# A change to a kernel

A Trainium2 kernel in Tile for eight cores. Each change is traced through the code before it is run; then its result is given, and at the end why.

## The inputs

From the reference program:

~~~python
kernel_name = 'mk_conv_seq_d1_conv_nhwc768_a1ea62'
~~~

The reference program's inputs, by name, type and shape, before any split over the cores:

~~~text
x: bfloat16 [1, 48, 48, 768]
L0_conv_qkv_w: bfloat16 [768, 2304]
L0_conv_qkv_b: bfloat16 [2304]
L0_conv_proj_w: bfloat16 [768, 768]
L0_conv_proj_b: bfloat16 [768]
L0_conv_rel_pos_h: bfloat16 [95, 64]
L0_conv_rel_pos_w: bfloat16 [95, 64]
L0_conv_ln1_g: bfloat16 [768]
L0_conv_ln1_b: bfloat16 [768]
L0_conv_ln2_g: bfloat16 [768]
L0_conv_ln2_b: bfloat16 [768]
L0_conv_mlp_w1: bfloat16 [768, 3072]
L0_conv_mlp_b1: bfloat16 [3072]
L0_conv_mlp_w2: bfloat16 [3072, 768]
L0_conv_mlp_b2: bfloat16 [768]
~~~

## The kernel

This version passes the check below.

~~~python
from contextlib import ExitStack
import numpy as np
import ml_dtypes
import concourse.bass as bass
from concourse import mybir
BF = mybir.dt.bfloat16
F32 = mybir.dt.float32
AF = mybir.ActivationFunctionType
ALU = mybir.AluOpType
AX = mybir.AxisListType
P = 128
TOK = 288
NH = 12
C = 768
HID = 3072
NB = 96
SAFE = 70.0
GROUPS = [list(range(8))]
def input_shard_spec():
    return {"x": (None, ("core_a", "core_b", "hbm"), None, None)}
def _onehot():
    o = np.zeros((64, 18, 8, 16), np.float32)
    for t in range(18):
        for r in range(8):
            h = 6 * r + t // 3
            o[47 - h, t, r, :] = 1.0
    for j in range(16):
        o[48 + 15 - j, :, :, j] = 1.0
    return o.reshape(64, 18 * 128).astype(ml_dtypes.bfloat16)
def kernel(tc, ins, outs):
    nc = tc.nc
    I = {k.replace("L0_conv_", ""): v[(slice(None),) * len(v.shape)] for k, v in ins.items()}
    out_d = outs[0][:, :, :, :].flatten().rearrange("(n c) -> n c", c=C)
    x_d = I["x"].flatten().rearrange("(a p c) -> p a c", a=3, p=NB)
    oneh_d = nc.inline_tensor(_onehot(), name="onehot_keys")
    iden_d = nc.inline_tensor(np.eye(128, dtype=ml_dtypes.bfloat16), name="identity_bf16")
    st = ExitStack()
    cst = st.enter_context(tc.sbuf_pool(name="cst", bufs=1))
    print("sbuf remaining", nc.sbuf_bytes_remaining)
    ident = cst.tile([P, P], BF, name="ident")
    vecT = cst.tile([P, 72], F32, name="vecT")
    vecU = cst.tile([P, 42], F32, name="vecU")
    negh = cst.tile([P, 1], F32, name="negh")
    projw = cst.tile([P, 6, C], BF, name="projw")
    w1 = cst.tile([P, 6, HID], BF, name="w1")
    xb = cst.tile([NB, 3, C], F32, name="xb")
    attnT = cst.tile([P, 6, TOK], BF, name="attnT")
    elp = st.enter_context(tc.sbuf_pool(name="elp", bufs=1))
    offs = [0]
    def early(shape, name, dt=BF):
        n = int(np.prod(shape[1:])) * mybir.dt.size(dt)
        n = (n + 31) // 32 * 32
        t = elp.tile(shape, dt, name=name, offset=offs[0])
        offs[0] += n
        return t
    wqkv = early([P, 3, 3, 6, 256], "wqkv")
    xnT = early([P, 6, TOK], "xnT")
    kst = early([P, 6, TOK], "kst")
    xoff = offs[0]
    xsb = early([NB, 3, C], "xsb")
    pbb = early([NB, C], "pbb")
    vecr = early([30, P], "vecr")
    vecs = early([42, P], "vecs")
    relr = early([P, 2, 64], "relr")
    w2 = elp.tile([P, 24, C], BF, name="w2", offset=0)
    pleft1 = elp.tile([P, 18, 4, 32], BF, name="pleft1", offset=xoff)
    qh = elp.tile([P, 3, TOK], BF, name="qh", offset=36864)
    vh = elp.tile([P, 18, 65], BF, name="vh", offset=36864 + 1728)
    ats = ExitStack()
    atp = ats.enter_context(tc.sbuf_pool(name="atp", bufs=1))
    relT = atp.tile([P, 2, 192], BF, name="relT")
    qaug = atp.tile([P, NH, 3, TOK], BF, name="qaug")
    kaugs = atp.tile([P, 2, 18, P], BF, name="kaugs")
    kaug = [kaugs[:, i] for i in range(2)]
    kgs = atp.tile([P, 6, 8, TOK], BF, name="kgs")
    vst = [atp.tile([P, 3, 260], BF, name=f"vst{i}") for i in range(3)]
    vgs = atp.tile([P, 3, 18, 260], BF, name="vgs")
    attn = atp.tile([P, 2, C], BF, name="attn")
    attn3 = atp.tile([P, C], BF, name="attn3")
    pleft = [atp.tile([P, 18, 4, 32], BF, name="pleft"), pleft1]
    wk = ats.enter_context(tc.sbuf_pool(name="wkA", bufs=2))
    nc.vector.memset(w1[:, 0, 0:512], 0.0)
    nc.vector.memset(relT[:], 0.0)
    nc.vector.memset(qaug[64:128, :, 0, :], 0.0)
    for a in (0, 1, 2):
        (nc.scalar if a == 1 else nc.sync).dma_start(out=xsb[:, a, :], in_=x_d[:, a, :])
    nc.scalar.preload_act_table(AF.Exp)
    nc.sync.dma_start(out=ident[:], in_=iden_d[:, :])
    wq_d = I["qkv_w"].rearrange("(k p) n -> p k n", p=P)
    def load_w(g, s):
        return nc.sync.dma_start(out=wqkv[:, g, s], in_=wq_d[:, :, s * C + g * 256:s * C + g * 256 + 256])
    load_w(0, 1)
    pid = nc.gpsimd.partition_id()
    rows = [("ln1_g", 18, 6), ("ln1_b", 24, 6), ("qkv_b", 0, 18), ("ln2_g", 30, 6), ("ln2_b", 36, 6),
            ("mlp_b2", 42, 6), ("mlp_b1", 48, 24)]
    for n, r0, k in rows[:3]:
        nc.scalar.dma_start(out=vecr[r0:r0 + k, :], in_=I[n].rearrange("(r c) -> r c", c=P))
    nc.gpsimd.memset(relr[:], 0.0)
    nc.gpsimd.memset(negh[:], -0.5)
    nc.gpsimd.dma_start(out=relr[0:53, 0, :], in_=I["rel_pos_h"][bass.ds(pid * 6, 53), :])
    nc.gpsimd.dma_start(out=relr[0:95, 1, :], in_=I["rel_pos_w"][:, :])
    load_w(0, 0)
    load_w(0, 2)
    for i in range(2):
        nc.sync.dma_start(out=kaug[i][64:128], in_=oneh_d[:, :].rearrange("p (t c) -> p t c", c=P))
    nc.sync.dma_start(out=pbb[:], in_=I["proj_b"].partition_broadcast(NB))
    for w_ in (1, 0, 2):
        load_w(1, w_)
    for n, r0, k in rows[3:]:
        nc.sync.dma_start(out=vecs[r0 - 30:r0 - 30 + k, :], in_=I[n].rearrange("(r c) -> r c", c=P))
    def after(dma, ins_):
        tc.add_manual_dep(dma.ins, ins_.ins.name, mybir.DependencyInfo(mybir.DependencyClass.Sync, mybir.DependencyReason.DATA),
                          reason="load later")
    EN = mybir.EngineType
    ms = ExitStack()
    ms.enter_context(tc.manual_schedule(engines={EN.PE, EN.DVE, EN.Activation}))
    ps = ExitStack()
    psS = ps.enter_context(tc.psum_pool(name="psS", bufs=2))
    psV = ps.enter_context(tc.psum_pool(name="psV", bufs=2))
    psM = ps.enter_context(tc.psum_pool(name="psM", bufs=2))
    qn = [0]
    def bank(dt=F32):
        qn[0] += 1
        cols = 512 if dt == F32 else 1024
        if qn[0] % 2:
            return psM.tile([P, cols], dt, name="mm", tag="mm")
        return psV.tile([P, cols], dt, name="pv", tag="pv")
    wide = [True]
    def mmtile(dt=F32, cols=512):
        if wide[0]:
            return bank(dt)
        return psM.tile([P, cols], dt, name="mm", tag="mm")
    def layernorm_stats(src):
        stt = wk.tile([NB, 2, 6], F32, name="stt", tag="stt", bufs=3)
        mv = wk.tile([NB, 2], F32, name="mv", tag="mv", bufs=3)
        rstd = wk.tile([NB, 1], F32, name="rstd", tag="rstd", bufs=3)
        for i in range(2):
            nc.vector.bn_stats(stt[:, i, :], src[:, i * 384:(i + 1) * 384])
        nc.vector.bn_aggr(mv[:], stt[:].rearrange("p a b -> p (a b)"))
        nc.vector.tensor_scalar(mv[:, 1:2], mv[:, 1:2], 1e-5, None, ALU.add)
        nc.gpsimd.tensor_tensor(rstd[:], mv[:, 1:2], negh[0:NB], ALU.pow)
        return mv, rstd
    def layernorm_apply(src, st_, y=None):
        if y is None:
            y = wk.tile([NB, C], BF, name="lny", tag="lny", bufs=3)
        nc.vector.tensor_scalar(y[:], src, st_[0][:, 0:1], st_[1][:], ALU.subtract, ALU.mult)
        return y
    def warm(n, cols=512):
        pw = psM.tile([P, 512], F32, name="mm", tag="mm")
        for _ in range(n):
            nc.tensor.matmul(pw[:, 0:cols], w1[:, 0, 0:P], w1[:, 0, 0:cols], start=True, stop=True)
    warm(72, 64)
    warm(32, 128)
    xp = [psS.tile([P, 1024], F32, name="s", tag="s") for _ in range(2)]
    xpb = [t[:].bitcast(BF) for t in xp]
    def xslot(m):
        o = {0: 0, 1: TOK, 2: 2 * TOK, 3: 1024, 4: 0, 5: TOK}[m]
        return xpb[m // 4][:, o:o + TOK]
    junk = projw[0:NB, 3, :]
    sm = wk.tile([NB, 4], F32, name="sm")
    mv2 = wk.tile([NB, 2], F32, name="mv", tag="mv", bufs=3)
    rs2 = wk.tile([NB, 1], F32, name="rstd", tag="rstd", bufs=3)
    nc.scalar.activation(junk, xsb[:, 2, :], AF.Identity, accum_out=sm[:, 0:1])
    nc.scalar.activation(junk, xsb[:, 2, :], AF.Square, accum_out=sm[:, 1:2])
    lns = [layernorm_stats(xsb[:, a, :]) for a in range(2)]
    nc.vector.tensor_scalar(mv2[:, 0:1], sm[:, 0:1], 1.0 / C, None, ALU.mult)
    nc.vector.tensor_scalar(sm[:, 2:3], sm[:, 1:2], 1.0 / C, 1e-5, ALU.mult, ALU.add)
    ys = [layernorm_apply(xsb[:, 0, :], lns[0], projw[0:NB, 0, :])]
    nc.vector.scalar_tensor_tensor(sm[:, 3:4], mv2[:, 0:1], mv2[:, 0:1], sm[:, 2:3], ALU.mult, ALU.subtract)
    nc.vector.tensor_scalar(mv2[:, 1:2], sm[:, 3:4], -1.0, 1e-5, ALU.mult, ALU.max)
    nc.gpsimd.tensor_tensor(rs2[:], mv2[:, 1:2], negh[0:NB], ALU.pow)
    lns.append((mv2, rs2))
    ys += [layernorm_apply(xsb[:, a, :], lns[a], projw[0:NB, a, :]) for a in (1, 2)]
    for a in range(3):
        for m in range(6):
            nc.tensor.transpose(xslot(m)[:, a * NB:(a + 1) * NB], ys[a][:, m * P:(m + 1) * P], ident[0:NB, 0:NB])
        if a == 1:
            pt0 = mmtile(BF, 1024)
            nc.tensor.transpose(pt0[:, 0:30], vecr[:], ident[0:30, 0:30])
            nc.vector.tensor_copy(vecT[:, 0:30], pt0[:, 0:30])
    pt = mmtile(BF, 1024)
    for i in range(2):
        nc.tensor.transpose(pt[0:64, i * P:(i + 1) * P], relr[:, i, :], ident[:])
    for m in (0, 4, 1, 5, 2, 3):
        if m < 4:
            nc.vector.tensor_scalar(xnT[:, m, :], xslot(m), vecT[:, 18 + m:19 + m], vecT[:, 24 + m:25 + m], ALU.mult, ALU.add)
        else:
            nc.scalar.activation(xnT[:, m, :], xslot(m), AF.Identity, bias=vecT[:, 24 + m:25 + m], scale=vecT[:, 18 + m:19 + m])
    for i in range(2):
        nc.scalar.copy(relT[0:64, i, 64 - 64 * i:192 - 64 * i], pt[0:64, i * P:(i + 1) * P])
    for g in range(3):
        nc.gpsimd.memset(vst[g][:].rearrange("p a (h c) -> p a h c", c=65)[:, :, :, 64:65], 1.0)
    zsel = wk.tile([P, 2], BF, name="zsel", bufs=1)
    sst = wk.tile([P, 4], F32, name="sst", bufs=1)
    kall = wk.tile([P, 8], F32, name="kall", bufs=1)
    flag = wk.tile([1, 1], mybir.dt.int32, name="flag", bufs=1)
    sstb = wk.tile([P, 4], BF, name="sstb", bufs=1)
    smx = wk.tile([4, 1], BF, name="smx", bufs=1)
    mx = wk.tile([1, 4], F32, name="mx", bufs=1)
    ones = wk.tile([1, P], BF, name="ones", bufs=1)
    rjunk = wk.tile([P, 64], BF, name="rjunk", bufs=1)
    half = wk.tile([P, 4], F32, name="half", bufs=1)
    nc.gpsimd.memset(zsel[:], 0.0)
    nc.gpsimd.memset(zsel[0:64, 0:1], 1.0)
    nc.gpsimd.memset(zsel[64:128, 1:2], 1.0)
    nc.gpsimd.memset(sst[:], 0.0)
    nc.gpsimd.memset(ones[:], 1.0)
    nc.gpsimd.memset(half[:], 0.5)
    sq = wqkv[:, 0].rearrange("p a b c -> p (a b c)")[:, 0:12 * TOK].rearrange("p (s m t) -> p s m t", s=2, t=TOK)
    def square(g, n):
        if n < 2:
            q2 = qaug[0:64, 4 * g + n:4 * g + n + 3:2, 0, :]
            nc.vector.tensor_tensor(sq[64 * n:64 * n + 64, 0, 2 * g:2 * g + 2, :], q2, q2, ALU.mult)
        else:
            k2 = kst[:, 2 * g:2 * g + 2, :]
            nc.vector.tensor_tensor(sq[:, 1, 2 * g:2 * g + 2, :], k2, k2, ALU.mult)
    def table_norm(i_):
        nc.scalar.activation(rjunk[:], relr[:, i_, :], AF.Square, accum_out=sst[:, 2 + i_:3 + i_])
    nmx = wk.tile([P, 6], F32, name="nmx", bufs=1)
    def norm_mm(s_, j0):
        pn = mmtile()
        for j in range(2):
            for b, q0 in enumerate((0, 128, 160)):
                o = j * 6 + b * 2
                nc.tensor.matmul(pn[:, o:o + 2], sq[:, s_, j0 + j, q0:q0 + P], zsel[:], start=True, stop=True)
        nc.vector.tensor_reduce(nmx[:, 3 * s_ + j0 // 2:3 * s_ + j0 // 2 + 1], pn[:, 0:12], AX.X, ALU.max)
    def norms():
        nc.vector.tensor_reduce(sst[:, 0:2], nmx[:].rearrange("p (s c) -> p s c", s=2), AX.X, ALU.max)
        kx = wk.tile([P, 1], F32, name="kx", bufs=1)
        nc.gpsimd.tensor_copy(kx[:], sst[:, 1:2])
        n = cc.remote_dma_broadcast_einops(kall[:], kx[:], remote_sem=cc.sems[7], repeat="R p f -> S p (R f)")
        cc.wait_inc(cc.sems[7], n, acquire=[kall[:]])
    def norm_max1():
        nc.vector.tensor_reduce(sst[:, 1:2], kall[:], AX.X, ALU.max)
        nc.vector.tensor_copy(sstb[:], sst[:])
    def norm_max2():
        pt = mmtile(BF, 1024)
        nc.tensor.transpose(pt[0:4, 0:P], sstb[:], ident[:])
        nc.vector.tensor_reduce(smx[:], pt[0:4, 0:P], AX.X, ALU.max)
    def norm_max3():
        pt = mmtile(BF, 1024)
        nc.tensor.transpose(pt[0:1, 0:4], smx[:], ident[0:4, 0:4])
        nc.vector.tensor_copy(mx[:], pt[0:1, 0:4])
        nc.gpsimd.tensor_tensor(mx[:], mx[:], half[0:1], ALU.pow)
        nc.gpsimd.tensor_tensor(mx[:, 1:2], mx[:, 1:2], mx[:, 2:3], ALU.add)
        nc.gpsimd.tensor_tensor(mx[:, 1:2], mx[:, 1:2], mx[:, 3:4], ALU.add)
        nc.gpsimd.tensor_tensor(mx[:, 0:1], mx[:, 0:1], mx[:, 1:2], ALU.mult)
        nc.gpsimd.tensor_scalar(flag[:], mx[:, 0:1], SAFE, None, ALU.is_gt)
    cs = ExitStack()
    cc = cs.enter_context(tc.collective(replica_groups=GROUPS, sems=8,
                                        shared_outs=[kgs[:, p] for p in range(6)] + [vgs[:, g] for g in range(3)] + [kall[:]]))
    sK = {0: cc.sems[0], 1: cc.sems[1], 2: cc.sems[2], 3: cc.sems[2], 4: cc.sems[6], 5: cc.sems[3]}
    sV = [cc.sems[4], cc.sems[5], cc.sems[6]]
    def k_pair(p, pk=None, ks=range(6)):
        g, o = p // 2, (p % 2) * P
        pk = pk or mmtile()
        for k in ks:
            nc.tensor.matmul(pk[:, 0:TOK], wqkv[:, g, 1, k, o:o + P], xnT[:, k, :], start=k == 0, stop=k == 5)
        if 5 not in ks:
            return pk
        nc.vector.tensor_scalar(kst[:, p, :], pk[:, 0:TOK], vecT[:, 6 + p:7 + p], 0.125, ALU.add, ALU.mult)
        return cc.remote_dma_broadcast_einops(kgs[:, p], kst[:, p, :], remote_sem=sK[p], repeat="R p f -> S p R f")
    def q_pair(p):
        g, o = p // 2, (p % 2) * P
        pq = mmtile()
        for k in (0, 4, 1, 2, 5, 3):
            nc.tensor.matmul(pq[:, 0:TOK], wqkv[:, g, 0, k, o:o + P], xnT[:, k, :], start=k == 0, stop=k == 3)
        for e in range(2):
            src = pq[64 * e:64 * e + 64, 0:TOK]
            b = vecT[64 * e:64 * e + 64, p:p + 1]
            if p == 1:
                nc.scalar.activation(qaug[0:64, 2 * p + e, 0, :], src, AF.Identity, bias=b)
            else:
                nc.vector.tensor_scalar(qaug[0:64, 2 * p + e, 0, :], src, b, None, ALU.add)
    def rel_w(h0, nh, rst):
        qv = qaug[0:112, h0:h0 + nh, 0, :]
        wn = 64 // nh
        def width(w0):
            pr = mmtile()
            for w in range(w0, w0 + wn):
                o = (w - w0) * nh * 6
                nc.tensor.matmul(pr[:, o:o + nh * 6], relT[0:112, 1, w:w + P], qv[:, :, w::48], start=True, stop=True)
            dst = rst.rearrange("p h (r w) -> p h r w", w=48)[:, :, :, w0:w0 + wn]
            src = pr[0:48, 0:384].rearrange("p (w h r) -> p h r w", h=nh, r=6)
            (nc.scalar.copy if h0 == 0 and w0 == 16 else nc.vector.tensor_copy)(dst, src)
            if w0 + wn == 48:
                for u in range(3):
                    (nc.gpsimd if h0 == 0 and u == 1 else nc.sync).dma_start(out=qaug[112:128, h0:h0 + nh, u, :], in_=rst[32 - 16 * u:48 - 16 * u])
        return [lambda w0=w0: width(w0) for w0 in range(0, 48, wn)]
    def rel_h(h0, nh=4):
        qv = qaug[0:112, h0:h0 + nh, 0, :]
        def height(r0):
            pr = mmtile()
            for r in range(r0, r0 + 2):
                o = (r - r0) * nh * 48
                nc.tensor.matmul(pr[:, o:o + nh * 48], relT[0:112, 0, r:r + P], qv[:, :, r * 48:(r + 1) * 48], start=True, stop=True)
            dst = qaug[64:112, h0:h0 + nh, 0, r0 * 48:(r0 + 2) * 48].rearrange("p h (r w) -> p h r w", w=48)
            src = pr[64:112, 0:nh * 96].rearrange("p (r h w) -> p h r w", h=nh, w=48)
            (nc.scalar.copy if h0 == 0 and r0 != 2 else nc.vector.tensor_copy)(dst, src)
        return [lambda r0=r0: height(r0) for r0 in (0, 2, 4)]
    def version(h):
        nc.vector.tensor_copy(qaug[0:112, h, 1:3, :], qaug[0:112, h, 0:1, :].to_broadcast([112, 2, TOK]))
    vlast = [None] * 3
    def v_piece(g, a, pv=None, ks=range(6)):
        pv = pv or mmtile()
        if a == 2:
            for k in ks:
                for c in range(4):
                    nc.tensor.matmul(pv[32 * c:32 * c + 32, 0:64], xnT[:, k, 256:288], wqkv[:, g, 2, k, c * 64:c * 64 + 64],
                                     start=k == 0, stop=k == 5, skip_group_check=True)
            for c in range(4):
                vlast[g] = (nc.scalar.copy if g == 0 and c % 2 == 0 else nc.vector.tensor_copy)(
                    vst[g][0:32, 2, c * 65:c * 65 + 64], pv[32 * c:32 * c + 32, 0:64])
            return
        for k in ks:
            nc.tensor.matmul(pv[:, 0:256], xnT[:, k, a * P:(a + 1) * P], wqkv[:, g, 2, k, :], start=k == 0, stop=k == 5)
        if 5 not in ks:
            return pv
        vlast[g] = (nc.scalar.copy if g == 0 else nc.vector.tensor_copy)(vst[g][:, a, :].rearrange("p (h c) -> p h c", c=65)[:, :, 0:64],
                                         pv[:, 0:256].rearrange("p (h c) -> p h c", c=64))
    def v_send(g):
        n = 0
        for a, t in enumerate((8, 8, 2)):
            n += cc.remote_dma_broadcast_einops(vgs[:, g, a * 8:a * 8 + t, :], vst[g][0:t * 16, a, :], remote_sem=sV[g],
                                                repeat="R (t j) c -> S (R j) t c", sizes=dict(t=t, j=16))
        if g < 2:
            cc.wait_inc(sV[g], n, acquire=[vgs[:, g]])
        else:
            cc.wait_inc(sV[g], n + kincs[4], acquire=[vgs[:, g], kgs[:, 4]])
    def kwait(ps_, incs):
        cc.wait_inc(sK[ps_[0]], sum(incs), acquire=[kgs[:, p] for p in ps_])
    def reorder(h):
        ka = kaug[h % 2]
        src = kgs[64 * (h % 2):64 * (h % 2) + 64, h // 2].rearrange("p R (t j) -> p t R j", j=16)
        for i in range(3):
            nc.vector.tensor_copy(ka[0:64, 6 * i:6 * i + 6, :].rearrange("p t (R j) -> p t R j", j=16), src[:, 6 * i:6 * i + 6])
    pvs, ptiles, stiles = {}, {}, {}
    def score(i):
        h, r = divmod(i, 6)
        ka = kaug[h % 2]
        s = stiles[i] = psS.tile([P, 1024], F32, name="s", tag="s")
        for u in range(3):
            for hf in range(2):
                i6 = 2 * u + hf
                o = (i6 // 3) * 512 + (i6 % 3) * 144
                nc.tensor.matmul(s[:, o:o + 144], ka[:, 3 * r + u, :], qaug[:, h, u, hf * 144:hf * 144 + 144], start=True, stop=True)
    def expo(i):
        s = stiles.pop(i)
        p = ptiles[i] = wk.tile([P, 3, TOK], BF, name="p", tag="p", bufs=4)
        return nc.scalar.activation(p[:].rearrange("p a b -> p (a b)").rearrange("p (b c) -> p b c", b=2),
                                    s[:].rearrange("p (b c) -> p b c", b=2)[:, :, 0:432], AF.Exp)
    def pvmm(i):
        h, r = divmod(i, 6)
        if r == 0:
            pvs[h] = psV.tile([P, 512], F32, name="pv", tag="pv")
        pv, p = pvs[h], ptiles.pop(i)
        hg, ho = h // 4, (h % 4) * 65
        nc.vector.tensor_copy(pleft[hg % 2][:, 3 * r:3 * r + 3, h % 4, :], p[:, :, 256:288])
        for u in range(3):
            for n in range(2):
                nc.tensor.matmul(pv[:, n * 65:n * 65 + 65], p[:, u, n * 128:n * 128 + 128], vgs[:, hg, 3 * r + u, ho:ho + 65],
                                 start=(r == 0 and u == 0 and n == 0), stop=(r == 5 and u == 2 and n == 1), skip_group_check=True)
        if r == 5:
            pv3 = pv[:, 0:130].rearrange("p (i c) -> p i c", c=65)
            rc = wk.tile([P, 2, 1], F32, name="rc", tag="rc")
            nc.vector.reciprocal(rc[:], pv3[:, :, 64:65])
            nc.vector.tensor_tensor(attn[:, :, h * 64:h * 64 + 64], pv3[:, :, 0:64], rc[:].to_broadcast([P, 2, 64]), ALU.mult)
    attnl = {}
    def left_mm(g, pl=None, ts=range(18)):
        if pl is None:
            pl = mmtile() if g < 2 else psV.tile([P, 512], F32, name="pv", tag="pv")
        for t in ts:
            for c in range(4):
                nc.tensor.matmul(pl[32 * c:32 * c + 32, 0:65], pleft[g % 2][:, t, c, :], vgs[:, g, t, c * 65:c * 65 + 65],
                                 start=t == 0, stop=t == 17, skip_group_check=True)
        if 17 not in ts:
            return pl
        rl = wk.tile([P, 1], F32, name="rl", tag="rl")
        al = attnl[g] = wk.tile([P, 2, 64], BF, name="al", tag="al")
        nc.vector.reciprocal(rl[:], pl[:, 64:65])
        for e in range(2):
            nc.vector.tensor_scalar(al[:, e, :], pl[:, 0:64], rl[:], None, ALU.mult)
    def left_tr(g):
        pt = mmtile(BF, 1024) if g < 2 else psV.tile([P, 1024], BF, name="pv", tag="pv")
        nc.tensor.transpose(pt[:, 0:P], attnl.pop(g)[:].rearrange("p a b -> p (a b)"), ident[:])
        for m in (2 * g, 2 * g + 1):
            for e in range(2):
                q = slice(64 * e, 64 * e + 64)
                o = 32 * (2 * (m - 2 * g) + e)
                if g < 2:
                    nc.vector.tensor_scalar(attnT[q, m, 256:288], pt[q, o:o + 32], vecT[q, 12 + m:13 + m], None, ALU.add)
                else:
                    nc.scalar.activation(attnT[q, m, 256:288], pt[q, o:o + 32], AF.Identity, bias=vecT[q, 12 + m:13 + m])
    def attn_tr(m):
        pt = mmtile(BF, 1024) if m < 5 else psV.tile([P, 1024], BF, name="pv", tag="pv")
        for i in range(2):
            nc.tensor.transpose(pt[:, i * P:(i + 1) * P], attn[:, i, m * P:(m + 1) * P], ident[:])
        nc.vector.tensor_scalar(attnT[:, m, 0:256], pt[:, 0:256], vecT[:, 12 + m:13 + m], None, ALU.add)
    pps = {}
    def proj_mm(a, ks):
        if a not in pps:
            if a == 0:
                pps[a] = [psM.tile([P, 512], F32, name="mm", tag="mm") for _ in range(2)]
            else:
                t = psS.tile([P, 1024], F32, name="s", tag="s")
                pps[a] = [t[:, 0:512], t[:, 512:1024]]
        for k in ks:
            for n in range(2):
                nc.tensor.matmul(pps[a][n][0:NB, 0:384], attnT[:, k, a * NB:(a + 1) * NB], projw[:, k, n * 384:(n + 1) * 384],
                                 start=k == 0, stop=k == 5, skip_group_check=a < 2)
    def exact_attention():
        flat = pleft[0][:].rearrange("p t c q -> p (t c q)")
        macc = flat[:, 0:6 * TOK].bitcast(F32).rearrange("p (a b) -> p a b", a=3)
        nm = flat[0:1, 6 * TOK:8 * TOK].rearrange("p (a b) -> p a b", a=2)
        oacc = wk.tile([P, 3, 65], F32, name="oacc", bufs=1)
        mf = flat[:, 0:6 * TOK].bitcast(F32).rearrange("p (b c) -> p b c", b=2)
        s_ = psS.tile([P, 1024], F32, name="s", tag="s")
        def scores(e, r, shift):
            for i6 in range(6):
                u, hf = divmod(i6, 2)
                o = (i6 // 3) * 512 + (i6 % 3) * 144
                nc.tensor.matmul(s_[:, o:o + 144], kaugs[:].rearrange("p e t c -> p (e t c)")[:, bass.ds(e * 2304 + r * 384 + u * 128, 128)],
                                 qh[:, u, hf * 144:hf * 144 + 144],
                                 start=i6 % 3 == 0, stop=not shift and i6 % 3 == 2, skip_group_check=True)
            for i6 in range(6 if shift else 0):
                hf = i6 % 2
                o = (i6 // 3) * 512 + (i6 % 3) * 144
                for part in range(2):
                    nc.tensor.matmul(s_[:, o:o + 144], ones[:], nm[:, part, hf * 144:hf * 144 + 144],
                                     start=False, stop=part == 1 and i6 % 3 == 2, skip_group_check=True)
            return s_[:].rearrange("p (b c) -> p b c", b=2)[:, :, 0:432]
        def head(g, pp, e):
            pr = g * 2 + pp
            nc.vector.tensor_copy(qh[:].rearrange("p a b -> p (a b)"),
                                  qaug[:].rearrange("p h a b -> p (h a b)")[:, bass.ds(pr * (6 * TOK) + e * 3 * TOK, 3 * TOK)])
            nc.vector.tensor_copy(vh[:].rearrange("p (o t) c -> p o t c", o=1), vgs[:, bass.ds(g, 1), :, bass.ds(pp * 130 + e * 65, 65)])
            nc.vector.memset(macc, -3.0e38)
            nc.vector.memset(oacc[:], 0.0)
            with tc.For_i(0, 6) as r:
                nc.vector.tensor_tensor(mf, mf, scores(e, r, False), ALU.max)
            nc.vector.tensor_tensor(macc[:, 0, :], macc[:, 0, :], macc[:, 1, :], ALU.max)
            nc.vector.tensor_tensor(macc[:, 0, :], macc[:, 0, :], macc[:, 2, :], ALU.max)
            nc.gpsimd.partition_all_reduce(macc[:, 1, :], macc[:, 0, :], P, bass.bass_isa.ReduceOp.max)
            nc.vector.tensor_scalar(nm[:, 0, :], macc[0:1, 1, :], -1.0, None, ALU.mult)
            nc.vector.tensor_tensor(macc[0:1, 2, :], macc[0:1, 1, :], nm[:, 0, :], ALU.add)
            nc.vector.tensor_scalar(nm[:, 1, :], macc[0:1, 2, :], -1.0, None, ALU.mult)
            with tc.For_i(0, 6) as r:
                s3 = scores(e, r, True)
                p = wk.tile([P, 3, TOK], BF, name="p", tag="p", bufs=4)
                nc.scalar.activation(p[:].rearrange("p a b -> p (a b)").rearrange("p (b c) -> p b c", b=2), s3, AF.Exp)
                pv = psV.tile([P, 512], F32, name="pv", tag="pv")
                for u in range(3):
                    for n, q0 in enumerate((0, 128, 160)):
                        nc.tensor.matmul(pv[:, n * 65:n * 65 + 65], p[:, u, q0:q0 + 128],
                                         vh[:].rearrange("p t c -> p (t c)")[:, bass.ds(r * 195 + u * 65, 65)],
                                         start=u + n == 0, stop=u == 2 and n == 2, skip_group_check=True)
                nc.vector.tensor_tensor(oacc[:], oacc[:], pv[:, 0:195].rearrange("p (i c) -> p i c", c=65), ALU.add)
            rc = wk.tile([P, 3, 1], F32, name="rc", tag="rc")
            nc.vector.reciprocal(rc[:], oacc[:, :, 64:65])
            for i_ in range(3):
                dst = attn[:, i_, bass.ds(pr * 128 + e * 64, 64)] if i_ < 2 else attn3[:, bass.ds(pr * 128 + e * 64, 64)]
                nc.vector.tensor_scalar(dst, oacc[:, i_, 0:64], rc[:, i_, :], None, ALU.mult)
        with tc.For_i(0, 3) as g:
            with tc.For_i(0, 2) as pp:
                for e in range(2):
                    nc.vector.tensor_copy(kaugs[0:64, e].rearrange("p t (R j) -> p t R j", j=16),
                                          kgs[64 * e:64 * e + 64, bass.ds(g * 2 + pp, 1)].rearrange("p o R (t j) -> p (o t) R j", j=16))
                with tc.For_i(0, 2) as e:
                    head(g, pp, e)
        with tc.For_i(0, 6) as m:
            pt = psV.tile([P, 1024], BF, name="pv", tag="pv")
            for i in range(2):
                nc.tensor.transpose(pt[:, i * P:(i + 1) * P], attn[:, i, bass.ds(m * P, P)], ident[:])
            nc.tensor.transpose(pt[:, 256:384], attn3[:, bass.ds(m * P, P)], ident[:])
            aT = attnT[:].rearrange("p m t -> p (m t)")
            nc.vector.tensor_scalar(aT[:, bass.ds(m * TOK, 256)], pt[:, 0:256], vecT[:, bass.ds(m + 12, 1)], None, ALU.add)
            nc.vector.tensor_scalar(aT[:, bass.ds(m * TOK + 256, 32)], pt[:, 352:384], vecT[:, bass.ds(m + 12, 1)], None, ALU.add)
    kincs = {}
    def k_last(p, pk=None, ks=range(6)):
        kincs[p] = k_pair(p, pk, ks)
        if 5 not in ks:
            return kincs[p]
        if p < 2:
            kwait([p], [kincs[p]])
        elif p == 5:
            kwait([p], [kincs[p]])
        elif p == 3:
            kwait([p - 1, p], [kincs[p - 1], kincs[p]])
    def both(*fs):
        def run():
            for f in fs:
                f()
        return run
    def kl(p):
        return lambda: k_last(p)
    def ql(p):
        return lambda: q_pair(p)
    def vl(h):
        return lambda: version(h)
    def in_parts(f, *args):
        box = []
        return [lambda: box.append(f(*args, ks=(0, 1))),
                lambda: f(*args, box[0], (2, 3)),
                lambda: f(*args, box[0], (4, 5))]
    def v_work(g):
        return [lambda a=a: v_piece(g, a) for a in range(2)] + [lambda: (v_piece(g, 2), v_send(g))]
    for f in [ql(0), ql(1), kl(0)] + rel_w(0, 4, w1[0:48, 1, 0:4 * TOK].rearrange("p (h t) -> p h t", h=4)) + rel_h(0):
        f()
    version(0)
    reorder(0)
    for h in (1, 2, 3):
        version(h)
    for f in v_work(0):
        f()
    for s in (1, 0, 2):
        after(load_w(2, s), vlast[0])
    ptv = mmtile(BF, 1024)
    nc.tensor.transpose(ptv[:, 0:42], vecs[:], ident[0:42, 0:42])
    nc.vector.tensor_copy(vecU[:], ptv[:, 0:42])
    wide[0] = False
    rst = w1[0:48, 2, 0:8 * TOK].rearrange("p (h t) -> p h t", h=8)
    vw = v_work(1)
    fill = [kl(1), kl(2), kl(3), ql(2), ql(3), ql(4), ql(5), vw[0]] + rel_w(4, 8, rst) + rel_h(4)
    fill += [both(vw[1], vl(4), vl(5)), both(vw[2], vl(6), vl(7))]
    for n in range(3):
        fill[n + 1] = both(fill[n + 1], lambda n=n: square(0, n), (lambda n=n: table_norm(n)) if n < 2 else (lambda: None))
    score(0)
    score(1)
    for i in range(72):
        e = expo(i)
        if i == 2:
            for a in range(3):
                after(nc.gpsimd.tensor_tensor(xb[:, a, :], xsb[:, a, :], pbb[:], ALU.add), e)
        if i == 18:
            after(nc.sync.dma_start(out=projw[:], in_=I["proj_w"].rearrange("(k p) n -> p k n", p=P)), e)
        if 21 <= i < 39 and i % 3 == 0:
            k = i // 3 - 7
            after(nc.sync.dma_start(out=w1[:, k, :], in_=I["mlp_w1"][k * P:(k + 1) * P, :]), e)
        if i == 19:
            assert not fill, len(fill)
            def left_parts(g):
                box = []
                return [lambda: box.append(left_mm(g, None, range(6))),
                        lambda: left_mm(g, box[0], range(6, 12)),
                        lambda: left_mm(g, box[0], range(12, 18))]
            def nop():
                pass
            fill = in_parts(k_last, 4) + in_parts(v_piece, 2, 0) + in_parts(v_piece, 2, 1)
            fill += [lambda: (v_piece(2, 2), v_send(2))]
            for n in range(3):
                fill[2 * n] = both(fill[2 * n], lambda n=n: square(1, n))
            fill += left_parts(0)
            k5 = in_parts(k_last, 5)
            fill += [both(f, vv) for f, vv in zip(rel_h(8, 2), (lambda: square(2, 0), nop, both(vl(8), vl(9))))]
            fill += [k5[0], nop, k5[1], nop, k5[2]]
            fill += [both(f, vv) for f, vv in zip(rel_h(10, 2), (lambda: square(2, 1), lambda: square(2, 2), both(vl(10), vl(11))))]
            fill += [lambda s_=s_, j0=j0: norm_mm(s_, j0) for s_ in range(2) for j0 in (0, 2, 4)] + [norms]
            assert 19 + len(fill) >= 48
            fill += left_parts(1)
            fill += [lambda: attn_tr(0), norm_max1, lambda: attn_tr(1), norm_max2, lambda: attn_tr(2), norm_max3, lambda: attn_tr(3),
                     lambda: left_tr(0), lambda: attn_tr(4), lambda: left_tr(1)]
            print("fill ends at", 19 + len(fill))
        if fill:
            fill.pop(0)()
            if i == 0:
                fill.pop(0)()
        if i == 69:
            unsafe = nc.values_load(flag[0:1, 0:1], min_val=0, max_val=1)
        if i % 6 == 0 and i < 66:
            reorder(i // 6 + 1)
        if i + 2 < 72:
            score(i + 2)
        if i in (63, 65, 67, 69, 71):
            proj_mm(0, [(i - 63) // 2])
        pvmm(i)
    assert not fill
    w2_d = I["mlp_w2"]
    for k in range(6):
        nc.sync.dma_start(out=w2[:, 4 * k:4 * k + 4, :], in_=w2_d[k * 512:(k + 1) * 512, :].rearrange("(a p) n -> p a n", p=P))
    cs.close()
    left_mm(2)
    attn_tr(5)
    proj_mm(1, range(2))
    left_tr(2)
    proj_mm(0, [5])
    with tc.If(unsafe > 0):
        exact_attention()
        proj_mm(0, range(6))
        proj_mm(1, range(2))
    ats.close()
    tl = st.enter_context(tc.sbuf_pool(name="tl", bufs=1, reuse_waits="tile"))
    wk = st.enter_context(tc.sbuf_pool(name="wkB", bufs=2, reuse_waits="tile"))
    x1 = tl.tile([NB, 3, C], F32, name="x1")
    xn2T = tl.tile([P, 6, 3, NB], BF, name="xn2T")
    hT = tl.tile([P, 24, 3, NB], BF, name="hT")
    yst = tl.tile([NB, 3, C], BF, name="yst")
    og = [tl.tile([NB, 8, C], BF, name="og0"), None, None]
    og[1] = tl.tile([NB, 8, C], BF, name="og1")
    og[2] = tl.tile([NB, 8, C], BF, name="og2")
    fs = ExitStack()
    fc = fs.enter_context(tc.collective(replica_groups=GROUPS, sems=8, shared_outs=[o[:] for o in og]))
    def resid(a):
        for n in range(2):
            c = slice(n * 384, (n + 1) * 384)
            nc.vector.tensor_tensor(x1[:, a, c], pps[a][n][0:NB, 0:384], xb[:, a, c], ALU.add)
    def ln2_tr(a, y):
        if a == 0:
            pts = [bank(BF) for _ in range(2)]
        else:
            t = psS.tile([P, 1024], F32, name="s", tag="s")[:].bitcast(BF)
            pts = [t[:, 0:1024], t[:, 1024:2048]]
        for m in range(6):
            nc.tensor.transpose(pts[m // 4][:, (m % 4) * NB:(m % 4 + 1) * NB], y[:, m * P:(m + 1) * P], ident[0:NB, 0:NB])
        for m in (0, 4, 1, 5, 2, 3):
            s = pts[m // 4][:, (m % 4) * NB:(m % 4 + 1) * NB]
            if m < 4 or a > 0:
                nc.vector.tensor_scalar(xn2T[:, m, a, :], s, vecU[:, m:m + 1], vecU[:, 6 + m:7 + m], ALU.mult, ALU.add)
            else:
                nc.scalar.activation(xn2T[:, m, a, :], s, AF.Identity, bias=vecU[:, 6 + m:7 + m], scale=vecU[:, m:m + 1])
    def mlp1(a, bs=range(24)):
        for b in bs:
            pm = bank()
            for k in (0, 4, 1, 5, 2, 3):
                nc.tensor.matmul(pm[:, 0:NB], w1[:, k, b * P:(b + 1) * P], xn2T[:, k, a, :], start=k == 0, stop=k == 3)
            nc.scalar.activation(hT[:, b, a, :], pm[:, 0:NB], AF.Gelu, bias=vecU[:, 18 + b:19 + b])
    def mlp2_mm(a, m, mid=None):
        pm = bank()
        for k in range(24):
            if k == 12 and mid is not None:
                mid()
            nc.tensor.matmul(pm[:, 0:NB], w2[:, k, m * P:(m + 1) * P], hT[:, k, a, :], start=k == 0, stop=k == 23)
        yT = wk.tile([P, NB], BF, name="yT", tag="yT")
        nc.vector.tensor_scalar(yT[:], pm[:, 0:NB], vecU[:, 12 + m:13 + m], None, ALU.add)
        return yT
    def mlp2_tr(a, m, yT):
        pt = bank(BF)
        nc.tensor.transpose(pt[0:NB, 0:P], yT[:], ident[:])
        nc.vector.tensor_tensor(yst[:, a, m * P:(m + 1) * P], pt[0:NB, 0:P], x1[:, a, m * P:(m + 1) * P], ALU.add)
    out_v = out_d.rearrange("(R a p) c -> a p R c", a=3, p=NB)
    def send(a, c0, c1, sem):
        n = fc.remote_dma_broadcast_einops(og[a][:, :, c0:c1], yst[:, a, c0:c1], remote_sem=fc.sems[sem], repeat="R p f -> S p R f")
        fc.wait_inc(fc.sems[sem], n, acquire=[og[a][:, :, c0:c1]])
    def store(a, c0, c1):
        nc.sync.dma_start(out=out_v[a][:, :, c0:c1], in_=og[a][:, :, c0:c1])
    def mlp2(a, first=None):
        prev = None
        for m in range(6):
            def done(m=m, prev=prev):
                if m > 0:
                    mlp2_tr(a, m - 1, prev)
                if a == 2 and m in (2, 4, 5):
                    c0 = {2: 0, 4: 2, 5: 4}[m]
                    send(a, c0 * P, m * P, {2: 2, 4: 3, 5: 4}[m])
                    if m < 5:
                        store(a, c0 * P, m * P)
            prev = first if m == 0 and first is not None else mlp2_mm(a, m, done)
        def last():
            mlp2_tr(a, 5, prev)
            if a < 2:
                send(a, 0, C, a)
                store(a, 0, C)
            else:
                send(a, 5 * P, C, 5)
                store(a, 4 * P, C)
        return last
    resid(0)
    l0 = layernorm_stats(x1[:, 0, :])
    y0 = layernorm_apply(x1[:, 0, :], l0)
    proj_mm(1, range(2, 6))
    proj_mm(2, range(4))
    nc.scalar.preload_act_table(AF.Gelu)
    ln2_tr(0, y0)
    proj_mm(2, (4, 5))
    resid(1)
    l1 = layernorm_stats(x1[:, 1, :])
    y1 = layernorm_apply(x1[:, 1, :], l1)
    mlp1(0, range(0, 15))
    ln2_tr(1, y1)
    resid(2)
    l2 = layernorm_stats(x1[:, 2, :])
    y2 = layernorm_apply(x1[:, 2, :], l2)
    mlp1(0, range(15, 24))
    mlp1(1, range(0, 12))
    ln2_tr(2, y2)
    mlp1(1, range(12, 24))
    last = mlp2(0)
    y0T = mlp2_mm(1, 0, last)
    last = mlp2(1, y0T)
    mlp1(2, range(0, 2))
    last()
    mlp1(2, range(2, 24))
    mlp2(2)()
    fs.close()
    ms.close()
    ps.close()
    st.close()
~~~

## The check

Each version is built for the chip and then run in the instruction-level simulator with its race detector on. The run must end, and the outputs must be finite and agree with the reference within bounds. A version can fail by a data race, a semaphore race, a deadlock, NaN or inf, wrong values, a read of memory that it has not written, or a refusal by the build. The simulator fills memory that was never written with NaN and refuses most reads of bytes that still belong to an earlier tile. Tile gives a tile its slot at its first write; tiles of one tag take their slots in the order in which the code first writes them, while other ready work may be reordered; a deadlock over slots is found when the kernel is built. The race detector takes semaphore waits and drains, with what follows from them, as order. Queue order serves between TensorE's matmuls and transposes, except in the row-tile case below; on another engine it does not order a compute instruction's write after an earlier compute instruction's read, whatever the distance. It also counts as data races, when nothing orders them, two engines on one PSUM bank and 32-partition quadrant, reads included; two matmuls from different row tiles of one tiling mode into one bank and quadrant; and two Pool instructions in which different Q7 cores both read or both write the same 16 partitions, the cores being counted from each operand's start partition. A wait on an engine's compute instruction covers its earlier compute instructions. Most reads of SBUF or PSUM bytes last written under another tensor's name are refused, padding included.

## Change 1, to the kernel above

~~~diff
--- before.py
+++ after.py
@@ -44,6 +44,8 @@
     projw = cst.tile([P, 6, C], BF, name="projw")
     w1 = cst.tile([P, 6, HID], BF, name="w1")
     xb = cst.tile([NB, 3, C], F32, name="xb")
+    ln2s = [cst.tile([NB, n], F32, name=f"ln2s{n}") for n in (12, 2, 1)]
+    ln2s[0] = ln2s[0][:].rearrange("p (a b) -> p a b", a=2)
     attnT = cst.tile([P, 6, TOK], BF, name="attnT")
     elp = st.enter_context(tc.sbuf_pool(name="elp", bufs=1))
     offs = [0]
@@ -64,8 +66,7 @@
     relr = early([P, 2, 64], "relr")
     w2 = elp.tile([P, 24, C], BF, name="w2", offset=0)
     pleft1 = elp.tile([P, 18, 4, 32], BF, name="pleft1", offset=xoff)
-    qh = elp.tile([P, 3, TOK], BF, name="qh", offset=36864)
-    vh = elp.tile([P, 18, 65], BF, name="vh", offset=36864 + 1728)
+    x10 = elp.tile([NB, C], F32, name="x10", offset=36864)
     ats = ExitStack()
     atp = ats.enter_context(tc.sbuf_pool(name="atp", bufs=1))
     relT = atp.tile([P, 2, 192], BF, name="relT")
@@ -73,7 +74,11 @@
     kaugs = atp.tile([P, 2, 18, P], BF, name="kaugs")
     kaug = [kaugs[:, i] for i in range(2)]
     kgs = atp.tile([P, 6, 8, TOK], BF, name="kgs")
-    vst = [atp.tile([P, 3, 260], BF, name=f"vst{i}") for i in range(3)]
+    vsts = atp.tile([P, 3, 3, 260], BF, name="vsts")
+    vst = [vsts[:, i] for i in range(3)]
+    spare = vsts[:].rearrange("p g a c -> p (g a c)")
+    vh = spare[:, 0:1170].rearrange("p (t c) -> p t c", c=65)
+    qh = spare[:, 1170:2034].rearrange("p (a b) -> p a b", a=3)
     vgs = atp.tile([P, 3, 18, 260], BF, name="vgs")
     attn = atp.tile([P, 2, C], BF, name="attn")
     attn3 = atp.tile([P, C], BF, name="attn3")
@@ -130,13 +135,13 @@
         if wide[0]:
             return bank(dt)
         return psM.tile([P, cols], dt, name="mm", tag="mm")
-    def layernorm_stats(src):
-        stt = wk.tile([NB, 2, 6], F32, name="stt", tag="stt", bufs=3)
-        mv = wk.tile([NB, 2], F32, name="mv", tag="mv", bufs=3)
-        rstd = wk.tile([NB, 1], F32, name="rstd", tag="rstd", bufs=3)
+    def layernorm_stats(src, tiles=None):
+        stt = wk.tile([NB, 2, 6], F32, name="stt", tag="stt", bufs=3) if tiles is None else tiles[0]
+        mv = wk.tile([NB, 2], F32, name="mv", tag="mv", bufs=3) if tiles is None else tiles[1]
+        rstd = wk.tile([NB, 1], F32, name="rstd", tag="rstd", bufs=3) if tiles is None else tiles[2]
         for i in range(2):
             nc.vector.bn_stats(stt[:, i, :], src[:, i * 384:(i + 1) * 384])
-        nc.vector.bn_aggr(mv[:], stt[:].rearrange("p a b -> p (a b)"))
+        nc.vector.bn_aggr(mv[:], stt[:, :, :].rearrange("p a b -> p (a b)"))
         nc.vector.tensor_scalar(mv[:, 1:2], mv[:, 1:2], 1e-5, None, ALU.add)
         nc.gpsimd.tensor_tensor(rstd[:], mv[:, 1:2], negh[0:NB], ALU.pow)
         return mv, rstd
@@ -189,7 +194,7 @@
     for i in range(2):
         nc.scalar.copy(relT[0:64, i, 64 - 64 * i:192 - 64 * i], pt[0:64, i * P:(i + 1) * P])
     for g in range(3):
-        nc.gpsimd.memset(vst[g][:].rearrange("p a (h c) -> p a h c", c=65)[:, :, :, 64:65], 1.0)
+        nc.gpsimd.memset(vst[g].rearrange("p a (h c) -> p a h c", c=65)[:, :, :, 64:65], 1.0)
     zsel = wk.tile([P, 2], BF, name="zsel", bufs=1)
     sst = wk.tile([P, 4], F32, name="sst", bufs=1)
     kall = wk.tile([P, 8], F32, name="kall", bufs=1)
@@ -431,9 +436,9 @@
             return s_[:].rearrange("p (b c) -> p b c", b=2)[:, :, 0:432]
         def head(g, pp, e):
             pr = g * 2 + pp
-            nc.vector.tensor_copy(qh[:].rearrange("p a b -> p (a b)"),
+            nc.vector.tensor_copy(qh.rearrange("p a b -> p (a b)"),
                                   qaug[:].rearrange("p h a b -> p (h a b)")[:, bass.ds(pr * (6 * TOK) + e * 3 * TOK, 3 * TOK)])
-            nc.vector.tensor_copy(vh[:].rearrange("p (o t) c -> p o t c", o=1), vgs[:, bass.ds(g, 1), :, bass.ds(pp * 130 + e * 65, 65)])
+            nc.vector.tensor_copy(vh.rearrange("p (o t) c -> p o t c", o=1), vgs[:, bass.ds(g, 1), :, bass.ds(pp * 130 + e * 65, 65)])
             nc.vector.memset(macc, -3.0e38)
             nc.vector.memset(oacc[:], 0.0)
             with tc.For_i(0, 6) as r:
@@ -452,7 +457,7 @@
                 for u in range(3):
                     for n, q0 in enumerate((0, 128, 160)):
                         nc.tensor.matmul(pv[:, n * 65:n * 65 + 65], p[:, u, q0:q0 + 128],
-                                         vh[:].rearrange("p t c -> p (t c)")[:, bass.ds(r * 195 + u * 65, 65)],
+                                         vh.rearrange("p t c -> p (t c)")[:, bass.ds(r * 195 + u * 65, 65)],
                                          start=u + n == 0, stop=u == 2 and n == 2, skip_group_check=True)
                 nc.vector.tensor_tensor(oacc[:], oacc[:], pv[:, 0:195].rearrange("p (i c) -> p i c", c=65), ALU.add)
             rc = wk.tile([P, 3, 1], F32, name="rc", tag="rc")
@@ -583,14 +588,24 @@
     proj_mm(1, range(2))
     left_tr(2)
     proj_mm(0, [5])
+    x1 = [x10[:], None, None]
+    def resid(a):
+        for n in range(2):
+            c = slice(n * 384, (n + 1) * 384)
+            nc.vector.tensor_tensor(x1[a][:, c], pps[a][n][0:NB, 0:384], xb[:, a, c], ALU.add)
+    resid(0)
+    l0 = layernorm_stats(x1[0], ln2s)
     with tc.If(unsafe > 0):
         exact_attention()
         proj_mm(0, range(6))
         proj_mm(1, range(2))
+        resid(0)
+        layernorm_stats(x1[0], ln2s)
     ats.close()
     tl = st.enter_context(tc.sbuf_pool(name="tl", bufs=1, reuse_waits="tile"))
     wk = st.enter_context(tc.sbuf_pool(name="wkB", bufs=2, reuse_waits="tile"))
-    x1 = tl.tile([NB, 3, C], F32, name="x1")
+    x1t = tl.tile([NB, 2, C], F32, name="x1")
+    x1[1:] = [x1t[:, 0, :], x1t[:, 1, :]]
     xn2T = tl.tile([P, 6, 3, NB], BF, name="xn2T")
     hT = tl.tile([P, 24, 3, NB], BF, name="hT")
     yst = tl.tile([NB, 3, C], BF, name="yst")
@@ -599,10 +614,6 @@
     og[2] = tl.tile([NB, 8, C], BF, name="og2")
     fs = ExitStack()
     fc = fs.enter_context(tc.collective(replica_groups=GROUPS, sems=8, shared_outs=[o[:] for o in og]))
-    def resid(a):
-        for n in range(2):
-            c = slice(n * 384, (n + 1) * 384)
-            nc.vector.tensor_tensor(x1[:, a, c], pps[a][n][0:NB, 0:384], xb[:, a, c], ALU.add)
     def ln2_tr(a, y):
         if a == 0:
             pts = [bank(BF) for _ in range(2)]
@@ -626,16 +637,19 @@
     def mlp2_mm(a, m, mid=None):
         pm = bank()
         for k in range(24):
-            if k == 12 and mid is not None:
+            if k == (12 if a == 2 and m >= 4 else 24) and mid is not None:
                 mid()
+                mid = None
             nc.tensor.matmul(pm[:, 0:NB], w2[:, k, m * P:(m + 1) * P], hT[:, k, a, :], start=k == 0, stop=k == 23)
         yT = wk.tile([P, NB], BF, name="yT", tag="yT")
         nc.vector.tensor_scalar(yT[:], pm[:, 0:NB], vecU[:, 12 + m:13 + m], None, ALU.add)
+        if mid is not None:
+            mid()
         return yT
     def mlp2_tr(a, m, yT):
         pt = bank(BF)
         nc.tensor.transpose(pt[0:NB, 0:P], yT[:], ident[:])
-        nc.vector.tensor_tensor(yst[:, a, m * P:(m + 1) * P], pt[0:NB, 0:P], x1[:, a, m * P:(m + 1) * P], ALU.add)
+        nc.vector.tensor_tensor(yst[:, a, m * P:(m + 1) * P], pt[0:NB, 0:P], x1[a][:, m * P:(m + 1) * P], ALU.add)
     out_v = out_d.rearrange("(R a p) c -> a p R c", a=3, p=NB)
     def send(a, c0, c1, sem):
         n = fc.remote_dma_broadcast_einops(og[a][:, :, c0:c1], yst[:, a, c0:c1], remote_sem=fc.sems[sem], repeat="R p f -> S p R f")
@@ -663,22 +677,20 @@
                 send(a, 5 * P, C, 5)
                 store(a, 4 * P, C)
         return last
-    resid(0)
-    l0 = layernorm_stats(x1[:, 0, :])
-    y0 = layernorm_apply(x1[:, 0, :], l0)
+    y0 = layernorm_apply(x1[0], l0)
     proj_mm(1, range(2, 6))
     proj_mm(2, range(4))
     nc.scalar.preload_act_table(AF.Gelu)
     ln2_tr(0, y0)
     proj_mm(2, (4, 5))
     resid(1)
-    l1 = layernorm_stats(x1[:, 1, :])
-    y1 = layernorm_apply(x1[:, 1, :], l1)
+    l1 = layernorm_stats(x1[1])
+    y1 = layernorm_apply(x1[1], l1)
     mlp1(0, range(0, 15))
     ln2_tr(1, y1)
     resid(2)
-    l2 = layernorm_stats(x1[:, 2, :])
-    y2 = layernorm_apply(x1[:, 2, :], l2)
+    l2 = layernorm_stats(x1[2])
+    y2 = layernorm_apply(x1[2], l2)
     mlp1(0, range(15, 24))
     mlp1(1, range(0, 12))
     ln2_tr(2, y2)
~~~

### Trace

1. The diff in order.
   - cst gains three `ln2s` tiles; the first is kept as a `[p,2,6]` view.
   - In elp, `qh` and `vh` go and `x10` (F32) appears at offset 36864.
   - `layernorm_stats` takes optional tiles. The vst memset and the `qh`/`vh` uses are respelled.
   - `resid` and the stats of block 0 move ahead of `tc.If` and are repeated inside it. `x1` becomes a list.
   - In `mlp2_mm`, `mid` runs after `yT`, except at k == 12 for a == 2, m >= 4.

2. Space, in bytes per partition.
   - cst was 256+288+192+32+9216+36864+9216+3456 = 59520. The new tiles add 64+32+32, giving 59648.
   - elp: wqkv 27648, xnT to 31104, kst to 34560 (`xoff`), xsb to 39168, pbb to 40704, vecr and vecs to 41216, relr to 41472. `x10` spans 36864 to 39936, so elp does not grow.
   - atp: 768+20736+9216+27648+4704+28096+3072+1536+4608 = 100384, where `vsts` is 4680 padded to 4704 and the old three tiles padded to the same 4704.
   - wkA is about 9504: p takes 6912, oacc 800, al 512, and the rest is small.
   - The sum is 59648+41472+100384+9504 = 211008, against about 208 KiB = 212992. About 1.9 KiB is left. The tail pool shrinks by 3072, so space closes.

3. Who else owns the bytes of `x10`? w2 ends at 36864 exactly, so its loads do not touch it. xsb and pleft1 cover 34560 to 39168, and pbb covers 39168 to 40704.
   - xsb and pbb are last read by the `xb` adds at i == 2.
   - pleft1 holds group 1 (`pleft[hg % 2]`) and is last read by `left_parts(1)` inside the loop. Group 2 goes to pleft[0], so `left_mm(2)` does not read pleft1.
   - `resid(0)` comes after the loop, and its first write takes the bytes with a wait on those accessors. No later elp tile is written over 36864 to 39936, so `x10` survives to `mlp2_tr(0, m)`.

4. Is `x10` wholly written under its own name? `resid(0)` writes columns 0 to 383 and 384 to 767 on 96 partitions. `bn_stats` reads `src[:, 0:384]` and `src[:, 384:768]`, and `layernorm_apply(x1[0], l0)` reads the same rows. Nothing unwritten is read. Its inputs are finished: pps[0] got k = 0..4 at i = 63..71 and k = 5 from `proj_mm(0, [5])`, which carries stop. `xb[:, 0]` was filled at i == 2.

5. Does the branch still repair block 0? If it is taken, `proj_mm(0, range(6))` starts a fresh group at k == 0 in the same PSUM tiles, after the DVE read in the first `resid(0)`. That is a cross-engine write after read on a tracked tile, so a semaphore orders it. Then `resid(0)` and the stats overwrite `x10` and `ln2s`. If it is not taken, the earlier values stand. `y0` follows the If and reads `(mv, rstd)` from the same tiles on both paths, so `l0` names the right memory.

6. Are the `ln2s` views legal? `stt[:, i, :]` on the view is 6 wide. `stt[:, :, :].rearrange("p a b -> p (a b)")` restores 12 contiguous values, and on an ordinary tile it equals the old form. `mv[:, 1:2]` and `rstd[:]` are [96,1] F32. The pow stays on GpSimd with SBUF operands only; the Trainium skill's PSUM page bars that engine from PSUM, and none is involved. The DVE add to mv, the Pool read and the later DVE use are tracked through the tiles. The names ln2s12, ln2s2 and ln2s1 differ, so they do not share a slot.

7. Do `vh` and `qh` fit in `vsts`? It has 3*3*260 = 2340 elements. `vh` takes 0 to 1169 (18*65) and `qh` 1170 to 2033 (3*288). The last dynamic read of `vh` starts at 5*195 + 2*65 = 1105 and ends at 1170, in bounds. `qh` starts at byte 2340, a multiple of 2 as the Trainium skill's SBUF page asks of a bf16 operand. Each head writes both in full before its matmuls.

8. Can the `vh` copy overwrite `vst` while a broadcast still reads it? The sends read `vst[g][0:t*16, a, :]`. The reuse is inside the If, after all three `v_send` calls and `cs.close()`. Source and destination are now one tracked tile, so the copy waits for the DMA reads. In normal operation the views of g = 0, 1, 2 are disjoint at element offsets 0, 780 and 1560. Piece a == 2 writes partitions 0:32 and sends 0:32. The ones in column 64 come from the memset, which covers all three views. Nothing unwritten is sent.

9. Does the If now end the life of a tile badly? pps[0] has its last reader inside the If. Later `bank` tiles of tag "mm" wait on its release, and the If is one scheduled unit, so the wait can be met either way. Inside, `s_` takes the psS slot that pps[1] does not hold, and psV is used as it was. No new PSUM tile is allocated.

10. `mlp2_mm` slots. For a = 0, m = 1: `pm` takes mm, 24 matmuls run, yT(1) is written, then `done` transposes yT(0) through a "pv" tile. Two yT are live and bufs is 2. At m = 2, yT(2) takes the slot of yT(0), already read. For `mlp2_mm(1, 0, last)`, yT(0,5) and yT(1,0) are live, then `last` consumes the former. m = 5 behaves like m = 1.
    - Does a wait close a cycle? PE transposes yT(m-1) after its matmuls, and DVE writes yT(m) needing only those matmuls. No cycle forms.
    - For a == 2, m = 4 and 5, `mid` runs at k == 12 and is cleared, so it runs once. Elsewhere k == 24 never occurs and the trailing call runs it once. `send` and `store` keep their order and their semaphores: 2, 3, 4, 5.

11. `x1[1:]` is filled before `resid(1)`, and `mlp2_tr` indexes `x1[a]` with blocks 1 and 2 at x1t 0 and 1. `wk` is not used by the early stats call, so closing wkA is harmless.

12. Weighing: no step ended in a fault. The riskiest new access is the F32 write to `x10` over old pleft1, xsb and pbb bytes. It closes because pleft1's last reader is `left_mm(1, box[0], range(12, 18))`, before `resid(0)`, and w2 stops at 36864. A remaining doubt is the 1.9 KiB of SBUF margin. The forecast is a pass.

Verdict before the run: it passes the check (chance of passing: 87 in 100).

### Result

The version passed the check.

## Why change 1 passed

A near version deadlocked:

~~~text
concourse.bass_interp.DeadlockException: Deadlock detected!
Tile qh_122 (needed by I-2467, BassTileLoopBlock from kernel.py::466) is waiting for a slot of tag 'offset=36864 bytes=1728 bufs=1 align_bytes=32' of pool 'elp' (bufs=1); live tiles on the bytes of that tag's free slots: x10_121.
If tiles on the same bytes must be live at the same time, give one of them other bytes, for example with offset= or a larger ring window.
Core 0 deadlocked waiting for tile slot qh_122 (space=SB, bytes=221184, tag=Some("offset=36864 bytes=1728 bufs=1 align_bytes=32_elp_109")) in instruction I-2467
[cut]
~~~

From that version to this one (the hunks that bear on the fault; 2 others are left out):

~~~diff
--- before.py
+++ after.py
@@ -68,6 +68,4 @@
     pleft1 = elp.tile([P, 18, 4, 32], BF, name="pleft1", offset=xoff)
     x10 = elp.tile([NB, C], F32, name="x10", offset=36864)
-    qh = elp.tile([P, 3, TOK], BF, name="qh", offset=36864)
-    vh = elp.tile([P, 18, 65], BF, name="vh", offset=36864 + 1728)
     ats = ExitStack()
     atp = ats.enter_context(tc.sbuf_pool(name="atp", bufs=1))
@@ -77,5 +75,9 @@
     kaug = [kaugs[:, i] for i in range(2)]
     kgs = atp.tile([P, 6, 8, TOK], BF, name="kgs")
-    vst = [atp.tile([P, 3, 260], BF, name=f"vst{i}") for i in range(3)]
+    vsts = atp.tile([P, 3, 3, 260], BF, name="vsts")
+    vst = [vsts[:, i] for i in range(3)]
+    spare = vsts[:].rearrange("p g a c -> p (g a c)")
+    vh = spare[:, 0:1170].rearrange("p (t c) -> p t c", c=65)
+    qh = spare[:, 1170:2034].rearrange("p (a b) -> p a b", a=3)
     vgs = atp.tile([P, 3, 18, 260], BF, name="vgs")
     attn = atp.tile([P, 2, C], BF, name="attn")
@@ -435,7 +437,7 @@
         def head(g, pp, e):
             pr = g * 2 + pp
-            nc.vector.tensor_copy(qh[:].rearrange("p a b -> p (a b)"),
+            nc.vector.tensor_copy(qh.rearrange("p a b -> p (a b)"),
                                   qaug[:].rearrange("p h a b -> p (h a b)")[:, bass.ds(pr * (6 * TOK) + e * 3 * TOK, 3 * TOK)])
-            nc.vector.tensor_copy(vh[:].rearrange("p (o t) c -> p o t c", o=1), vgs[:, bass.ds(g, 1), :, bass.ds(pp * 130 + e * 65, 65)])
+            nc.vector.tensor_copy(vh.rearrange("p (o t) c -> p o t c", o=1), vgs[:, bass.ds(g, 1), :, bass.ds(pp * 130 + e * 65, 65)])
             nc.vector.memset(macc, -3.0e38)
             nc.vector.memset(oacc[:], 0.0)
~~~

The easiest place to break was the life of `x10` across `tc.If(unsafe > 0)`. `x10 = elp.tile([NB, C], F32, name="x10", offset=36864)` fills bytes 36864 to 39936. It is first written by `resid(0)` before the If and last read after it, in `mlp2_tr(0, m)` through `x1[a]`, so its bytes cannot be released while the If body runs.

The near version kept `qh` at the same offset 36864 (1728 bytes, to 38592). Its first write is in `head`, inside the If. The message names the pair: `qh_122`, needed by a `BassTileLoopBlock`, waits for a slot while `x10_121` is live on those bytes. The loop block waits for `x10`'s release, and the release waits for readers placed after the If. Its `vh`, 38592 to 40932, overlapped `x10` too; it would likely have waited as well (not run).

Here `vh = spare[:, 0:1170]...` and `qh = spare[:, 1170:2034]...` are slices of `vsts`, which already holds its slot, so entering the arm needs no new elp slot. The sends that read `vsts` stand before the If.

In the earlier passing kernel `qh` was safe at 36864 because `x1` lived in pool `tl`, opened after the If. The rule comes from the check's text (slot at first write) and the message.

On a chip. No chip run of this version is shown, and a pass in the simulator leaves that open.

The trace in hindsight. The forecast was right. Step 3 decided it with "No later elp tile is written over 36864 to 39936", which holds only because `qh` and `vh` left elp. Steps 7 and 8 closed their new place: 18*65 = 1170, 1170 + 864 = 2034 of 2340 elements, last `vh` read 1105 to 1170.

Step 12 put the greatest risk on the earlier owners of the bytes (pleft1, xsb, pbb). The near run shows the sharper risk was a tile first written inside the If while `x10` is live; the trace never tied the move of `qh` to that. The result settles the doubt over the 1.9 KiB margin. Nothing printed shows that the run took the arm.

To carry over. When a change makes a tile at a fixed offset live across an If whose body also writes it, as `resid(0)` does to `x10` here, check every other tile on those bytes for a first write inside the If body: it waits for a release that comes only after the If.
